# Raw-Bass group normalisation and two-direction 1-D convolution scan over W, with two image pairs run eight steps apart

A Trainium2 kernel in raw Bass, reviewed for correctness before it was run.

## The reference

~~~python
import numpy as np
import jax
import jax.numpy as jnp
def _softmax(x, axis=-1):
    return jax.nn.softmax(x, axis=axis)
def _gelu(x):
    return jax.nn.gelu(x, approximate=True)
def _silu(x):
    return jax.nn.silu(x)
def _sigmoid(x):
    return jax.nn.sigmoid(x)
def _layernorm(x, axis=-1, eps=1e-05):
    m = jnp.mean(x, axis=axis, keepdims=True)
    v = jnp.var(x, axis=axis, keepdims=True)
    return (x - m) / jnp.sqrt(v + eps)
def _scatter_add(tgt, idx, src, axis=0):
    return tgt.at[idx].add(src)
def _segment_sum(src, seg, n):
    return jax.ops.segment_sum(src, seg, n)
kernel_name = 'mk_conv_preact_d1_conv_nchw2048_r4_e35d4c'
def setup_inputs(seed: int=0):
    np.random.seed(seed)
    _w = jnp.asarray
    def _rec_inputs():
        import jax
        import jax.numpy as jnp
        _gk = jax.random.key(seed)
        x = -0.0004039 + 1 * jax.random.normal(jax.random.fold_in(_gk, 1), (4, 512, 32, 48), jnp.float32)
        return x
    x = _rec_inputs()
    def _L0_conv_setup():
        import jax, jax.numpy as jnp
        import numpy as np
        key = jax.random.key(seed)
        k1, k2, k3 = jax.random.split(key, 3)
        N, C, H, W = (4, 512, 32, 48)
        feature = jax.random.normal(k1, (N, C, H, W), dtype=jnp.float32)
        conv_w = jax.random.normal(k2, (C, C, 1, 9), dtype=jnp.float32) * 0.01
        conv_b = jax.random.normal(k3, (C,), dtype=jnp.float32) * 0.01
        prelu_a = jnp.asarray(0.25, dtype=jnp.float32)
        return {'feature': feature, 'conv_w': conv_w, 'conv_b': conv_b, 'prelu_a': prelu_a}
    _L0_conv_all = _L0_conv_setup()
    _L0_conv_in = {k: v for k, v in _L0_conv_all.items() if k in ('conv_w', 'conv_b', 'prelu_a')}
    del _L0_conv_all
    return {'x': x, 'L0_conv_conv_w': _L0_conv_in['conv_w'], 'L0_conv_conv_b': _L0_conv_in['conv_b'], 'L0_conv_prelu_a': _L0_conv_in['prelu_a']}
def reference(x, L0_conv_conv_w, L0_conv_conv_b, L0_conv_prelu_a):
    import jax
    import jax.numpy as jnp
    def _L0_conv_ref(feature, conv_w, conv_b, prelu_a):
        import jax, jax.numpy as jnp
        import numpy as np
        Wc = conv_w[:, :, 0, 4]
        def step(prev, x_i):
            y = jnp.einsum('oc,nch->noh', Wc, prev) + conv_b[None, :, None]
            y = jnp.where(y >= 0, y, prelu_a * y)
            cur = y + x_i
            return (cur, cur)
        x = jnp.moveaxis(feature, 3, 0)
        _, fwd_rest = jax.lax.scan(step, x[0], x[1:])
        fl = jnp.concatenate([x[0:1], fwd_rest], axis=0)
        _, bwd_rest = jax.lax.scan(step, fl[-1], fl[:-1], reverse=True)
        out = jnp.concatenate([bwd_rest, fl[-1:]], axis=0)
        return jnp.moveaxis(out, 0, 3)
    def _gn(v, G=32, eps=1e-05):
        B_, C_, H_, W_ = v.shape
        g = v.reshape(B_, G, C_ // G, H_, W_)
        m = jnp.mean(g, axis=(2, 3, 4), keepdims=True)
        s = jnp.var(g, axis=(2, 3, 4), keepdims=True)
        return ((g - m) / jnp.sqrt(s + eps)).reshape(v.shape)
    def _ln_c(v, eps=1e-06):
        m = jnp.mean(v, axis=1, keepdims=True)
        s = jnp.var(v, axis=1, keepdims=True)
        return (v - m) / jnp.sqrt(s + eps)
    def _ln_t(v, eps=1e-05):
        m = jnp.mean(v, axis=-1, keepdims=True)
        s = jnp.var(v, axis=-1, keepdims=True)
        return (v - m) / jnp.sqrt(s + eps)
    def _to_tokens(v):
        B_, C_, H_, W_ = v.shape
        return v.reshape(B_, C_, H_ * W_).transpose(0, 2, 1)
    def _from_tokens(t, like):
        B_, C_, H_, W_ = like.shape
        return t.transpose(0, 2, 1).reshape(B_, C_, H_, W_)
    x = x + _L0_conv_ref(_gn(x), L0_conv_conv_w, L0_conv_conv_b, L0_conv_prelu_a)
    return x
_drawn_inputs = setup_inputs
def setup_inputs(seed=0):
    import zlib
    import numpy as np
    out = dict(_drawn_inputs(seed))
    spreads = {}
    factors = {'L0_conv_conv_b': 8.0}
    for name, (base, spread) in spreads.items():
        noise = np.random.default_rng([zlib.crc32(name.encode()), seed]).standard_normal(out[name].shape)
        drawn = base * np.exp(spread * noise) if base else spread * noise
        out[name] = jnp.asarray(drawn.astype(out[name].dtype))
    for name, factor in factors.items():
        out[name] = (out[name] * factor).astype(out[name].dtype)
    return out
~~~

## The kernel

A first version; none has passed the check yet.

The kernel keeps all of `x` and all scan states in SBUF. It group-normalises `x`, turns the middle tap of `conv_w` with TensorE transposes, then runs 47 forward and 47 backward recurrence steps in place. Images 0-1 (half A) and 2-3 (half B) share each matmul, with B eight steps behind A, so B's loading, statistics and normalisation hide behind A's first steps. PReLU is split into two ScalarE Relu passes (`above`, `below`), which VectorE folds into the state. The residual is added in place in `xio`, which is then stored.

~~~python
from contextlib import ExitStack
import concourse.bass as bass
from concourse import mybir
ALU = mybir.AluOpType
ACT = mybir.ActivationFunctionType
AXIS = mybir.AxisListType
F32 = mybir.dt.float32
F32R = mybir.dt.float32r
P = 128
GROUP = 16
EPS = 1e-5
SKEW = 8
UNITS = [(0, 0), (0, 1), (0, 2), (0, 3), (1, 0), (1, 1), (2, 0), (3, 0),
         (2, 1), (3, 1), (1, 2), (2, 2), (3, 2), (1, 3), (2, 3), (3, 3)]
def scan_program(nc, x, conv_w, conv_b, prelu_a, out):
    N, C, H, W = x.shape
    KT = C // P
    NG = N // 2
    COLS = NG * H
    TAPS = conv_w.shape[3]
    MID = TAPS // 2
    STEPS = 2 * (W - 1)
    FWD = W - 1
    LAST = STEPS + SKEW
    FEAT = KT * COLS
    BLK = H * W
    CHUNK = 12
    NBLK = KT * NG
    STAT = 512
    NSTAT = BLK // STAT
    assert KT == 4 and N == 4 and W % CHUNK == 0 and SKEW < CHUNK and SKEW % 2 == 0 and FWD % 2 == 1
    with ExitStack() as ctx:
        def sb(name, shape, dt=F32):
            return ctx.enter_context(nc.sbuf_tensor(name, shape, dt))
        def sem(name):
            return ctx.enter_context(nc.semaphore(name))
        xio = sb("xio", [P, 2, KT, COLS, W])
        state = sb("state", [P, 2, W, KT, COLS])
        w_t = sb("w_t", [P, KT, C])
        above = sb("above", [P, 2, KT, 2 * COLS])
        below = sb("below", [P, 2, KT, 2 * COLS])
        ident = sb("ident", [P, P])
        bias = sb("bias", [P, KT])
        neg_bias = sb("neg_bias", [P, KT])
        slope = sb("slope", [P, 1])
        neg_slope = sb("neg_slope", [P, 1])
        bstat = sb("bstat", [P, NBLK, NSTAT, 6])
        chan = sb("chan", [P, 2, 32])
        chan_t = sb("chan_t", [P, 2, 16])
        gsum = sb("gsum", [P, 2])
        gsum_t = sb("gsum_t", [P, 2, 16])
        gmean = sb("gmean", [P, 32])
        dev = sb("dev", [P, 32])
        gdev = sb("gdev", [P, 32])
        neg_mean = sb("neg_mean", [P, 2, NBLK])
        var_eps = sb("var_eps", [P, 2, NBLK])
        minus_half = sb("minus_half", [P, NBLK])
        rstd = sb("rstd", [P, 2, NBLK])
        psum = ctx.enter_context(nc.psum_tensor("psum", [P, 8, 512], F32))
        x_loaded = [sem(f"x_loaded{n}") for n in range(N)]
        w_loaded = [sem(f"w_loaded{o}") for o in range(KT)]
        small_loaded = sem("small_loaded")
        zeroed = sem("zeroed")
        ident_done = sem("ident_done")
        w_turned = sem("w_turned")
        w_ready = sem("w_ready")
        negated = sem("negated")
        stat_step = sem("stat_step")
        var_done = sem("var_done")
        rstd_done = sem("rstd_done")
        norm_a = sem("norm_a")
        norm_b = sem("norm_b")
        tile_done = sem("tile_done")
        above_done = sem("above_done")
        below_done = sem("below_done")
        part_done = sem("part_done")
        state_ready = sem("state_ready")
        out_ready = sem("out_ready")
        stored = sem("stored")
        SROW, XROW = 2 * W * FEAT, 2 * KT * COLS * W
        SHALF, XHALF = W * FEAT, KT * COLS * W
        def w_raw(o):
            t, room = (xio, XHALF) if o < 2 else (state, SHALF)
            base = room + (o % 2) * C * TAPS
            return bass.AP(t, base, [[SROW, P], [1, C * TAPS]])
        def w_raw_block(o, k):
            t, room = (xio, XHALF) if o < 2 else (state, SHALF)
            base = room + (o % 2) * C * TAPS + k * P * TAPS + MID
            return bass.AP(t, base, [[SROW, P], [TAPS, P]])
        def cols(mode):
            return {"A": slice(0, COLS), "B": slice(COLS, 2 * COLS), "AB": slice(0, 2 * COLS)}[mode]
        def halves(mode, wa, wb, base, step, whole, gap):
            if mode == "A":
                return wa * step + base, []
            if mode == "B":
                return wb * step + whole + base, []
            return wa * step + base, [[whole + gap * step, 2]]
        def state_tile(mode, wa, wb, gap, o):
            off, half = halves(mode, wa, wb, o * COLS, FEAT, SHALF, gap)
            return bass.AP(state, off, [[SROW, P]] + half + [[1, COLS]])
        def state_all(mode, wa, wb, gap):
            off, half = halves(mode, wa, wb, 0, FEAT, SHALF, gap)
            return bass.AP(state, off, [[SROW, P]] + half + [[1, FEAT]])
        def xio_all(mode, wa, wb, gap):
            off, half = halves(mode, wa, wb, 0, 1, XHALF, gap)
            return bass.AP(xio, off, [[XROW, P]] + half + [[W, FEAT]])
        def split(mode, ap):
            return ap.rearrange("p (g c) -> p g c", g=2) if mode == "AB" else ap
        def norm_in(g, b, w0):
            ct, n = b // NG, b % NG
            off = g * XHALF + ct * COLS * W + n * H * W + w0
            return bass.AP(xio, off, [[XROW, P], [1, CHUNK], [W, H]])
        def norm_out(g, b, w0):
            ct, n = b // NG, b % NG
            off = g * SHALF + w0 * FEAT + ct * COLS + n * H
            return bass.AP(state, off, [[SROW, P], [FEAT, CHUNK], [1, H]])
        block = ctx.enter_context(nc.Block())
        def positions(j, phase, back=0):
            fa, ba = j + (1 - back), j * -1 + (STEPS - 1 + back)
            if phase == "lead":
                return "A", fa, None, 0
            if phase == "both forward":
                return "AB", fa, None, -SKEW
            if phase == "turn":
                return "AB", ba, None, fa - SKEW - ba
            if phase == "both backward":
                return "AB", ba, None, SKEW
            return "B", None, ba + SKEW, 0
        def loop(eng, first, last, body):
            n = (last - first) // 2
            if n > 1:
                with eng.Fori(first, first + 2 * n, 2) as j:
                    body(j, first % 2)
                    body(j + 1, (first + 1) % 2)
            elif n == 1:
                body(first, first % 2)
                body(first + 1, (first + 1) % 2)
            if (last - first) % 2:
                body(last - 1, (last - 1) % 2)
        @block.sync
        def _(sp):
            def load_x(n):
                sp.dma_start(xio[:, n // NG, :, (n % NG) * H:(n % NG + 1) * H, :],
                             x[n].rearrange("(t p) h w -> p t h w", p=P)).then_inc(x_loaded[n], 16)
            for n in range(NG):
                load_x(n)
            w_rows = conv_w.rearrange("(o p) i a b -> o p (i a b)", p=P)
            for o in range(KT):
                sp.dma_start(w_raw(o), w_rows[o]).then_inc(w_loaded[o], 16)
            sp.wait_ge(w_turned, 2)
            for n in range(NG, N):
                load_x(n)
            def store(n):
                sp.dma_start(out[n].rearrange("(t p) h w -> p t h w", p=P),
                             xio[:, n // NG, :, (n % NG) * H:(n % NG + 1) * H, :]).then_inc(stored, 16)
            sp.wait_ge(out_ready, 1)
            for n in range(NG):
                store(n)
            sp.wait_ge(out_ready, 2)
            for n in range(NG, N):
                store(n)
            sp.wait_ge(stored, 16 * N)
        @block.tensor
        def _(pe):
            pe.wait_ge(ident_done, 2)
            for o in range(KT):
                pe.wait_ge(w_loaded[o], 16)
                for k in range(KT):
                    t = nc.tensor.transpose(psum[:, o, k * P:(k + 1) * P], w_raw_block(o, k), ident[:, :])
                t.then_inc(w_turned, 1)
            pe.wait_ge(w_ready, KT)
            pe.wait_ge(norm_a, 1)
            def slot(phase):
                def body(j, par):
                    mode, wa, wb, gap = positions(j, phase, back=1)
                    c = cols(mode)
                    seen = set()
                    for k, o in UNITS:
                        if k not in seen:
                            seen.add(k)
                            if not (isinstance(j, int) and j == 0):
                                pe.wait_ge(state_ready, j * 4 + (k - 3))
                        mm = nc.tensor.matmul(psum[:, 4 * par + o, c], w_t[:, k, o * P:(o + 1) * P],
                                              state_tile(mode, wa, wb, gap, k), start=k == 0, stop=k == 3)
                        if k == 3:
                            mm.then_inc(tile_done, 1)
                return body
            slot("lead")(0, 0)
            loop(pe, 1, SKEW, slot("lead"))
            pe.wait_ge(norm_b, 1)
            loop(pe, SKEW, FWD + 1, slot("both forward"))
            for j in range(FWD + 1, FWD + SKEW + 1):
                slot("turn")(j, j % 2)
            loop(pe, FWD + SKEW + 1, STEPS, slot("both backward"))
            loop(pe, STEPS, LAST, slot("drain"))
        @block.scalar
        def _(act):
            with nc.allow_non_contiguous_dma(reason="512 biases, once"):
                act.dma_start(bias[:, :], conv_b.rearrange("(t p) -> p t", p=P)).then_inc(small_loaded, 16)
                act.dma_start(slope[:, :], prelu_a.partition_broadcast(P)).then_inc(small_loaded, 16)
            act.wait_ge(small_loaded, 32)
            nc.scalar.mul(neg_bias[:, :], bias[:, :], -1.0).then_inc(negated, 1)
            nc.scalar.mul(neg_slope[:, :], slope[:, :], -1.0).then_inc(negated, 1)
            act.wait_ge(negated, 2)
            for o in range(KT):
                act.wait_ge(w_turned, o + 1)
                nc.scalar.copy(w_t[:, :, o * P:(o + 1) * P],
                               psum[:, o, :].rearrange("p (k c) -> p k c", k=KT)).then_inc(w_ready, 1)
            def slot(mode):
                c = cols(mode)
                def body(j, par):
                    for o in range(KT):
                        act.wait_ge(tile_done, j * 4 + (o + 1))
                        z = psum[:, 4 * par + o, c]
                        nc.scalar.activation(above[:, par, o, c], z, ACT.Relu, bias=bias[:, o:o + 1],
                                             scale=1.0).then_inc(above_done, 1)
                        nc.scalar.activation(below[:, par, o, c], z, ACT.Relu, bias=neg_bias[:, o:o + 1],
                                             scale=-1.0).then_inc(below_done, 1)
                return body
            loop(act, 0, SKEW, slot("A"))
            loop(act, SKEW, STEPS, slot("AB"))
            loop(act, STEPS, LAST, slot("B"))
        @block.vector
        def _(dve):
            steps = [0]
            def chained(ins):
                ins.then_inc(stat_step, 1)
                steps[0] += 1
                dve.wait_ge(stat_step, steps[0])
            def block_stats(g, b, s):
                ct, n = b // NG, b % NG
                flat = bass.AP(xio, g * XHALF + ct * COLS * W + n * BLK + s * STAT, [[XROW, P], [1, STAT]])
                return nc.vector.bn_stats(bstat[:, b, s, :], flat)
            def group_stats(g):
                for b in range(NBLK):
                    last = nc.vector.bn_aggr(chan[:, 0, 2 * b:2 * b + 2],
                                             bstat[:, b, :, :].rearrange("p s v -> p (s v)"))
                chained(last)
                def spread(src, dst):
                    chained(nc.vector.transpose(chan_t[:, :, :].rearrange("p a b -> p (a b)"), src))
                    chained(nc.vector.reduce_sum(gsum[:, :], chan_t[:, :, :], axis=AXIS.X))
                    chained(nc.vector.tensor_scalar(
                        gsum_t[:, :, :], gsum[:, :].unsqueeze(2).to_broadcast([P, 2, 16]),
                        1.0 / GROUP, None, ALU.mult))
                    chained(nc.vector.transpose(dst, gsum_t[:, :, :].rearrange("p a b -> p (a b)")))
                def pairs(t):
                    return t.rearrange("p (b v) -> p b v", v=2)
                spread(chan[:, 0, :], gmean[:, :])
                chained(nc.vector.tensor_scalar(neg_mean[:, g, :], pairs(gmean[:, 0:2 * NBLK])[:, :, 0],
                                                -1.0, None, ALU.mult))
                chained(nc.vector.tensor_tensor(dev[:, 0:NBLK], pairs(chan[:, 0, 0:2 * NBLK])[:, :, 0],
                                                neg_mean[:, g, :], ALU.add))
                chained(nc.vector.tensor_tensor(dev[:, 0:NBLK], dev[:, 0:NBLK], dev[:, 0:NBLK], ALU.mult))
                spread(dev[:, :], gdev[:, :])
                nc.vector.scalar_tensor_tensor(var_eps[:, g, :], gdev[:, 0:NBLK], EPS,
                                               pairs(gmean[:, 0:2 * NBLK])[:, :, 1],
                                               ALU.add, ALU.add).then_inc(var_done, 1)
            def normalise(g, b, w0):
                return nc.vector.tensor_scalar(norm_out(g, b, w0), norm_in(g, b, w0),
                                               neg_mean[:, g, b:b + 1], rstd[:, g, b:b + 1],
                                               ALU.add, ALU.mult)
            chained(nc.vector.memset(chan[:, :, :], 0.0))
            chained(nc.vector.memset(dev[:, :], 0.0))
            nc.vector.memset(minus_half[:, :], -0.5).then_inc(zeroed, 1)
            for n in range(NG):
                dve.wait_ge(x_loaded[n], 16)
                for ct in range(KT):
                    for s in range(NSTAT):
                        last = block_stats(0, ct * NG + n, s)
            chained(last)
            group_stats(0)
            dve.wait_ge(rstd_done, 1)
            for w0 in range(0, W, CHUNK):
                for b in range(NBLK):
                    last = normalise(0, b, w0)
            last.then_inc(norm_a, 1)
            dve.wait_ge(negated, 2)
            def slot(phase):
                def body(j, par):
                    mode, wa, wb, gap = positions(j, phase)
                    c = cols(mode)
                    def part(o):
                        dve.wait_ge(above_done, j * 4 + (o + 1))
                        st = state_tile(mode, wa, wb, gap, o)
                        nc.vector.tensor_tensor(st, split(mode, above[:, par, o, c]), st,
                                                ALU.add).then_inc(part_done, 1)
                    def whole(o):
                        dve.wait_ge(below_done, j * 4 + (o + 1))
                        dve.wait_ge(part_done, j * 4 + (o + 1))
                        st = state_tile(mode, wa, wb, gap, o)
                        nc.vector.scalar_tensor_tensor(st, split(mode, below[:, par, o, c]), neg_slope[:, 0:1],
                                                       st, ALU.mult, ALU.add).then_inc(state_ready, 1)
                    for o in range(KT):
                        part(o)
                        whole(o)
                return body
            def add_input(j, mode, wa, wb, gap):
                dve.wait_ge(state_ready, j * 4 + 4)
                place = xio_all(mode, wa, wb, gap)
                return nc.vector.tensor_tensor(place, place, state_all(mode, wa, wb, gap), ALU.add)
            def slot_out(phase):
                def body(j, par):
                    slot(phase)(j, par)
                    add_input(j, *positions(j, phase))
                return body
            todo = [(b, s) for n in range(NG) for b in range(n, NBLK, NG) for s in range(NSTAT)]
            per = -(-len(todo) // SKEW)
            for j in range(SKEW):
                slot("lead")(j, j % 2)
                for b, s in todo[j * per:(j + 1) * per]:
                    dve.wait_ge(x_loaded[NG + b % NG], 16)
                    last = block_stats(1, b, s)
            chained(last)
            group_stats(1)
            dve.wait_ge(rstd_done, 2)
            for b in range(NBLK):
                last = normalise(1, b, 0)
            last.then_inc(norm_b, 1)
            dve.wait_ge(norm_b, 1)
            late = [(w0, b) for w0 in range(CHUNK, W, CHUNK) for b in range(NBLK)]
            per = -(-len(late) // (CHUNK - 1))
            for j in range(SKEW, SKEW + CHUNK - 1):
                slot("both forward")(j, j % 2)
                for w0, b in late[(j - SKEW) * per:(j - SKEW + 1) * per]:
                    last = normalise(1, b, w0)
            chained(last)
            loop(dve, SKEW + CHUNK - 1, FWD, slot("both forward"))
            add_input(FWD - 1, "A", W - 1, None, 0)
            for j in range(FWD, FWD + SKEW):
                slot("turn")(j, j % 2)
                add_input(j, "A", STEPS - 1 - j, None, 0)
            add_input(FWD + SKEW - 1, "B", None, W - 1, 0)
            loop(dve, FWD + SKEW, STEPS - 1, slot_out("both backward"))
            j = STEPS - 1
            slot("both backward")(j, j % 2)
            add_input(j, *positions(j, "both backward")).then_inc(out_ready, 1)
            loop(dve, STEPS, LAST - 1, slot_out("drain"))
            j = LAST - 1
            slot("drain")(j, j % 2)
            add_input(j, *positions(j, "drain")).then_inc(out_ready, 1)
        @block.gpsimd
        def _(pool):
            nc.gpsimd.memset(ident[:, :], 0.0).then_inc(ident_done, 1)
            pool.wait_ge(ident_done, 1)
            nc.gpsimd.affine_select(out=ident[:, :], in_=ident[:, :], compare_op=ALU.not_equal, fill=1.0,
                                    base=0, pattern=[[-1, P]], channel_multiplier=1).then_inc(ident_done, 1)
            def inverse_std(g):
                pool.wait_ge(zeroed, 1)
                pool.wait_ge(var_done, g + 1)
                nc.gpsimd.tensor_tensor(rstd[:, g, :], var_eps[:, g, :], minus_half[:, :],
                                        ALU.pow).then_inc(rstd_done, 1)
            inverse_std(0)
            inverse_std(1)
_INS = {"x": "x", "conv_w": "L0_conv_conv_w", "conv_b": "L0_conv_conv_b", "prelu_a": "L0_conv_prelu_a"}
def kernel(**inputs):
    import numpy as np
    import concourse.bacc as bacc
    from concourse.bass_utils import run_bass_kernel_spmd
    nc = bacc.Bacc("TRN2", target_bir_lowering=False, num_devices=1, dynamic_dma_scratch_size=1024)
    arrays, aps = {}, []
    for name, key in _INS.items():
        a = np.atleast_1d(np.ascontiguousarray(inputs[key]))
        arrays[f"in_{name}"] = a
        aps.append(nc.dram_tensor(f"in_{name}", a.shape, mybir.dt.from_np(a.dtype), kind="ExternalInput").ap())
    x = arrays["in_x"]
    out = nc.dram_tensor("out_y", x.shape, mybir.dt.from_np(x.dtype), kind="ExternalOutput").ap()
    scan_program(nc, *aps, out)
    r = run_bass_kernel_spmd(nc, [arrays], core_ids=[0])
    return r.results[0]["out_y"]
~~~

## The check

The check is the build for the chip, then a run in the instruction-level simulator with its race detector on. The run must end, and the outputs must be finite and agree with the reference within bounds. The ways it can end:

A. it passes
B. a data race: two accesses to the same memory (SBUF, PSUM or DRAM) that nothing orders, a PSUM bank conflict among them
C. a semaphore race: a wait that different increments can meet, or an increment or clear that is not ordered with a wait and can change what the wait sees
D. deadlock or hang: instructions wait on each other for ever, whether the build finds the cycle, the simulator stops, or the run times out
E. NaN or inf turns up in an output or on the way
F. wrong values: finite, but they differ from the reference by more than the check allows
G. a read of memory that was never written or still holds another tile's data, or an access out of bounds
H. the build refuses the kernel: no space, an operand or instruction that the hardware rules do not allow, or a check of the builder such as low-precision accumulation
I. the chip stops the program with an error

## The review, before the run

**Space.** `xio` and `state` take 98,304 B per partition each. `w_t`, `above` and `below` add 16,384 B and the small tensors about 2.3 KB, for roughly 215.3 KB. That is above the 208 KiB left by a 16 KiB scratch, but `dynamic_dma_scratch_size=1024` leaves about 223 KiB. PSUM is exactly 8 banks.

**Raw weights in borrowed space.** Blocks 0-1 sit in `xio` half 1 and blocks 2-3 in `state` half 1. Each pair needs 9,216 of 12,288 elements. `sp.wait_ge(w_turned, 2)` holds x[2] and x[3] until PE has read blocks 0-1. `normalise(1, ...)` overwrites blocks 2-3 only after eight lead steps, which PE runs after its transposes. `SROW` equals `XROW` (24,576), so sharing it is harmless.

**PSUM.** Bank `4*par+o` is rewritten at step j after `state_ready >= 4j-3`. VectorE has then finished step j-2, including its `below_done` wait, so ScalarE has left the bank. `UNITS` visits k as 0,1,2,3 for every o, and each o has its own bank, so `start=k == 0` clears no other open group. `tile_done` rises in o order. Banks 0-3 pass from transposes to step 0 through `w_ready >= 4`.

**`above`/`below` reuse.** ScalarE's write at step j follows `tile_done(j)`. That follows PE's k=3 wait, `state_ready >= 4j`, so step j-2's reads are over.

**State indices.**
- A writes j+1 for j=0..46 and 93-j for j=47..93.
- B writes j-7 for j=8..54 and 101-j for j=55..101.
- PE sources with `back=1` are j or 94-j for A, and j-8 or 102-j for B.
- At j=47, "both forward" reads A at 47 and B at 39, which is right. The "turn" range on PE is 48..55 and on VectorE 47..54, each correct.
- The half step stays between 10,240 and 14,336 elements, within 16 bits.

**Counts.** All three consumers cover 102 steps of four increments, and odd loop tails keep parity. VectorE's `loop(dve, 19, 47)` is 28 steps, `loop(dve, 55, 93)` is 38, and `loop(dve, 94, 101)` is three pairs plus one.

**Late normalisation of B.** There are 24 blocks at three per step, finished at j=15. `chained(last)` comes after j=18, and w=12 is first touched at j=19. The first 12 columns are guarded by `norm_b` on both VectorE and PE. The increment is attached to an instruction three steps old; the wait still follows it.

**Same-engine hazards.** Part then whole uses `part_done`; `add_input` waits on `state_ready`. The statistics chain waits on `stat_step`. `normalise(0)` reaches step 0's state read through norm_a, PE and ScalarE.

**Residual and stores.** A's columns are added at j=46 (47), 47..54 (46..39), 55..92 (38..1) and 93 (0). B's column 47 is added after j=54, then 46..8 and 7..0. `out_ready` 1 therefore covers all of half A, and drain writes only half B.

**Statistics.** A 32x32 block transpose, sum over 16, broadcast and transpose back gives group means in place. Variance is mean channel variance plus mean squared deviation. `chan` and `dev` are zeroed, so their unused columns are defined. `inverse_std` has its inputs ordered by `zeroed` and `var_done`.

**Numerics.** Matmuls are fp32 throughout. `relu(z+b) - a*relu(-z-b)` equals the PReLU.

**Deadlock.** At `norm_b` PE has finished steps 0-7, which VectorE needs before it produces `norm_b`; x[2..3] depend only on early transposes. No cycle was found.

**Least trusted.** What the builder accepts deserves the least trust. The matmul writes a 2-D output `psum[:, bank, 0:128]` from a 3-D moving operand `[P, 2, 64]`, while the vector operands are carefully `split`. Offsets and wait values are loop-register expressions such as `j * -1 + (...)`. `ALU.pow` runs as a GpSimd `tensor_tensor`. Element counts agree and every range is in bounds, so none of these shows a concrete fault.

Chances: A 66%, B 7%, C 2%, D 4%, E 1%, F 5%, G 3%, H 11%, I 1%.

Forecast: A.

## The result

The version passed the check.

## Why

A single passing run is shown, and no variant of it. The orderings below are read from the code. The consequence of each slip is derived from the code and was not run.

**Raw weights under the second image pair.** Blocks 0 and 1 of `w_raw` occupy elements 0-9215 of `xio` half 1. `load_x(2)` writes 1536-element runs every 3072 elements there, so its third run, 6144-7679, lies inside block 1 (4608-9215). `sp.wait_ge(w_turned, 2)` holds it until PE has transposed both blocks. A wait for 1 would have ordered only block 0 and left block 1 racing with the load.

**Raw weights under B's state.** Blocks 2 and 3 occupy `state` half 1, where B's normalised columns go. VectorE reaches `normalise(1, b, 0)` only after eight lead steps, and PE begins those after all its transposes. On the reading side, `pe.wait_ge(norm_b, 1)` precedes step 8. `state_ready` alone would not do: step 8 waits for 29 to 32, values already reached by the end of step 7, before B is normalised. Without `norm_b`, PE could read raw weights as B's column 0.

**Late columns.** The 24 late normalisations run three per step and end at j=15. B first touches column 12 at j=19, because it writes column j-7. `chained(last)` sits before that loop, so the wait precedes the first use.

**PSUM banks.** Parity selects banks 0-3 or 4-7. PE's first matmul of step j waits for `state_ready >= 4j-3`. By then VectorE has passed every `below_done` wait of step j-2, so ScalarE's last read of those banks is over. In `UNITS` each output block sees k in order 0 to 3 in its own bank. `start=k == 0` therefore clears no other open sum, and `tile_done` rises in block order, as ScalarE's `j * 4 + (o + 1)` assumes.

**State update on one engine.** `part` and `whole` write the same bytes from VectorE. `dve.wait_ge(part_done, j * 4 + (o + 1))` stands between them. The Trainium skill's page "VectorE: DVE Perf Modes" says the drain between Vector instructions does not make such a read safe, so dropping this wait would leave the accumulation unordered.

**Counts across loops.** PE runs 1+7+40+8+38+8 steps and ScalarE 8+86+8, both 102. VectorE also covers j=0 to 101. `loop` peels an odd tail with its own parity, so no step is missed and `par` stays equal to j modulo 2. One lost step would leave later waits four increments short.

**The turn.** At step 47 PE is still in "both forward", while VectorE is already in "turn". PE reads A column 47 and VectorE writes column 46, which is the first backward step. Starting the PE turn one step earlier would leave A reading column 47, since 94-47 is 47; B would also read the same column, 39. That step agrees under either phase, and step 55 agrees in the same way under "turn" and "both backward" (A 39, B 47), so the steps that need "turn" on PE are 48 to 54.

**Output.** A's last addition is column 0 at j=93, which carries the first `out_ready`. The drain then writes half B only, so `store(0)` and `store(1)` read finished bytes.

**Numbers.** The fp32 path, the in-place group means and `relu(y) - a*relu(-y)` follow the reference algebraically. The margin inside the bounds is not shown. Nor does the evidence settle whether every wait is needed.

## On a chip

No chip run is shown, so the accuracy of the fp32 matmuls, the Relu passes and the `ALU.pow` on GpSimd, compounded over 94 dependent steps per image, is open there. The semaphore orderings come from the code and do not depend on simulated timing. The Trainium skill's page "PSUM — Partial Sum Buffer" says that two engines in one bank and quadrant at the same time raise an error on the chip, so the bank hand-over traced above is what such a run would lean on.

## The review in hindsight

The forecast was right. The deciding step was following each shared place through the semaphores with numbers: `state_ready >= 4j-3` for the PSUM banks, j=15 against j=19 for the late columns, and 102 steps on PE, ScalarE and VectorE. That answered the main race and step-count suspicions with lines of code.

The place it trusted least, a 3-D moving operand against a 2-D PSUM output together with loop-register offsets and wait values and `ALU.pow` on GpSimd, was accepted by the build. The review had already noted that the element counts agree and that no concrete fault followed.

One real gap is in the case for `norm_b`. The review says the first 12 columns are guarded by it on both engines, but does not show that `state_ready` alone would have let PE through at step 8. It also leaves out some small hand-overs, among them `dve.wait_ge(negated, 2)` for `neg_slope`, and `pe.wait_ge(ident_done, 2)` for the identity matrix. These two are ordered in the code, so the verdict does not change.

## What to carry to other kernels

When one buffer lends its space to another, work out the overlapping element ranges and find the wait that covers the last reader of each range. When a second stream joins a running pipeline, check whether the counter that paces the steps is already satisfied before the new stream's data exists; if so, the first use of that data needs some other ordering, such as a semaphore of its own. When loops are split into phases on several engines, add up the steps per engine and compare the columns each reads and writes at the phase borders. Keep a wait between two Vector instructions where the second reads what the first wrote, since the Trainium skill's page "VectorE: DVE Perf Modes" reports stale reads without one.
